# A change to a kernel

A Trainium2 kernel in raw Bass. Each change is traced through the code before it is run; then its result is given, and at the end why.

## The inputs

The reference program's inputs, by name, type and shape:

~~~text
x: float32 [625, 512]
src: int32 [20625]
dst: int32 [20625]
edge_type_2: int32 [20625]
L0_gnn_basis1: float32 [30, 512, 512]
L0_gnn_att1: float32 [2, 30]
L0_gnn_gate_w1: float32 [2, 512, 1]
L0_gnn_root1: float32 [512, 512]
L0_gnn_bias1: float32 [512]
L0_gnn_basis2: float32 [30, 512, 512]
L0_gnn_att2: float32 [2, 30]
L0_gnn_gate_w2: float32 [2, 512, 1]
L0_gnn_root2: float32 [512, 512]
L0_gnn_bias2: float32 [512]
L0_mix_W_qkv: float32 [512, 1536]
L0_mix_W_out: float32 [512, 512]
L0_mix_b_out: float32 [512]
L0_ffn_Wr: float32 [512, 8]
L0_ffn_br: float32 [8]
L0_ffn_W1: float32 [8, 512, 512]
L0_ffn_b1: float32 [8, 512]
L0_ffn_W2: float32 [8, 512, 512]
L0_ffn_b2: float32 [8, 512]
L1_gnn_W1: float32 [512, 128]
L1_gnn_b1: float32 [128]
L1_gnn_a1s: float32 [128]
L1_gnn_a1d: float32 [128]
L1_gnn_Wsk1: float32 [512, 128]
L1_gnn_bsk1: float32 [128]
L1_gnn_g1: float32 [128]
L1_gnn_be1: float32 [128]
L1_gnn_Wh1: float32 [16, 128, 512]
L1_gnn_bh1: float32 [16, 512]
L1_gnn_Wh2: float32 [16, 512, 128]
L1_gnn_bh2: float32 [16, 128]
L1_gnn_Wsk2: float32 [128, 1024]
L1_gnn_bsk2: float32 [1024]
L1_gnn_W2: float32 [128, 1024]
L1_gnn_b2: float32 [1024]
L1_gnn_a2s: float32 [1024]
L1_gnn_a2d: float32 [1024]
L1_gnn_g2: float32 [1024]
L1_gnn_be2: float32 [1024]
L1_gnn_Wsk3: float32 [1024, 512]
L1_gnn_bsk3: float32 [512]
L1_gnn_W3: float32 [1024, 512]
L1_gnn_b3: float32 [512]
L1_gnn_a3s: float32 [512]
L1_gnn_a3d: float32 [512]
L1_gnn_g3: float32 [512]
L1_gnn_be3: float32 [512]
L1_mix_Wq: float32 [512, 512]
L1_mix_Wkv: float32 [1024, 512]
L1_ffn_Wg: float32 [512, 8]
L1_ffn_W1: float32 [8, 512, 128]
L1_ffn_b1: float32 [8, 128]
L1_ffn_W2: float32 [8, 128, 512]
L1_ffn_b2: float32 [8, 512]
~~~

## The kernel

This version passes the check below. Parts that the changes do not touch are left out, as marked.

~~~python
from contextlib import ExitStack
import concourse.bass as bass
from concourse import mybir
ALU = mybir.AluOpType
ACT = mybir.ActivationFunctionType
AX_X = mybir.AxisListType.X
F32 = mybir.dt.float32
FR = mybir.dt.float32r
F16 = mybir.dt.float16
I32 = mybir.dt.int32
U32 = mybir.dt.uint32
P = 125
NT = 5
N = 625
ET = 165
SEGS = [(t, min(t + n, 165)) for k in range(0, 165, 22) for t, n in ((k, 8), (k + 8, 8), (k + 16, 6)) if t < 165]
KEY = 5760.0
MAGIC = 12582912.0
BIG = -1e30
PIECES = []
for _b in range(NT):
    _a = _b * N
# ... lines 23 to 26 left out
WIDE = ((0, 512), (512, N))
class Queue:
    def __init__(self, sem):
        self.sem, self.n, self.ops, self.seen, self.open = sem, 0, [], {}, []
    def __call__(self, fn, *after, inc=True):
        waits = []
        for s, v in after:
            if self.seen.get(id(s), 0) < v:
                self.seen[id(s)] = v
                waits.append((s, v))
        self.ops.append((waits, fn, inc))
        if inc:
            self.n += 1
        return (self.sem, self.n)
    def begin(self, reg, least):
        self.open.append((reg, least, self.n, self.ops, dict(self.seen)))
        self.ops = []
    def end(self):
        reg, least, n0, outer, seen = self.open.pop()
        body, self.ops, self.seen = self.ops, outer, seen
        self.ops.append((reg, least, n0, self.n - n0, body))
    def run(self, eng, ops=None):
        for op in self.ops if ops is None else ops:
            if len(op) == 5:
                reg, least, n0, n, body = op
                with eng.If_lt(reg, least):
                    eng.wait_ge(self.sem, n0)
                    eng.sem_inc(self.sem, n)
                with eng.Else():
                    self.run(eng, body)
                continue
            waits, fn, inc = op
            for s, v in waits:
                eng.wait_ge(s, v)
            ins = fn()
            if inc:
                ins.then_inc(self.sem, 1)
def build(nc, A, out):
    ctx = ExitStack()
    with ctx:
        def sb(name, shape, dt=F32):
            return ctx.enter_context(nc.sbuf_tensor(name, shape, dt))
        def sem(name):
            return ctx.enter_context(nc.semaphore(name))
        PS = ctx.enter_context(nc.psum_tensor("PS", [128, 4096], F32))
        X = sb("X", [128, NT, 512])
        D0 = sb("D0", [128, NT, N])
        D1 = sb("D1", [128, NT, N])
        ident = sb("ident", [128, 128])
        iota = sb("iota", [128, N], F16)
        ones = sb("ones", [128, 128])
        twos = sb("twos", [8, 128])
        zer = sb("zer", [128, 512], F16)
        bmask = sb("bmask", [128, 128])
        iota8 = sb("iota8", [128, 8])
        att = sb("att", [128, 2, 2])
        dmask = sb("dmask", [128, 2, 4])
        gw = sb("gw", [128, 2, 4, 2])
        gate = sb("gate", [128, NT, 2])
        st = sb("st", [128, NT, 12])
        mv = sb("mv", [128, NT, 2])
# ... lines 88 to 92 left out
        fb1 = sb("fb1", [128, 8, 4])
        sm = sb("sm", [128, 6, NT, 8])
        smi = sb("smi", [128, NT, 8], U32)
        sc = sb("sc", [128, 10, NT])
        bh1 = sb("bh1", [128, 16, 4])
        bh2 = sb("bh2", [128, 16])
        eb1 = sb("eb1", [128, 8])
        nmagic = sb("nmagic", [128, 1])
        eps = sb("eps", [128, 1])
        wa = sb("wa", [128, 2, 8])
        flags = sb("flags", [1, len(SEGS), NT])
        iflags = sb("iflags", [1, len(SEGS), NT], I32)
        tri = sb("tri", [128, P])
        pcol = sb("pcol", [128, 1])
        icnt = sb("icnt", [1, 8], I32)
        key = sb("key", [128, NT])
        arena = (nc.sbuf_base + 63) // 64 * 64
        sb("slab", [128, 42048 + 16])
        AR = nc.alloc_sbuf_tensor_at("AR", [128, 42048], F32, offset=arena)
        def fr(name, off, *dims, p=128):
            return nc.alloc_sbuf_tensor_at(name, [p, *dims], FR, offset=arena + 4 * off)
        def f32(v):
            return v.bitcast(F32)
        def ar(off, *dims, p=128):
            n = 1
            for d in dims:
                n *= d
            v = AR[0:p, off:off + n]
            if len(dims) == 1:
                return v
            names = "abcdefgh"[:len(dims)]
            return v.rearrange("p (%s) -> p %s" % (" ".join(names), " ".join(names)),
                               **{k: d for k, d in zip(names, dims)})
        oXN, oXT, oG, oZ, oW1, oW2, oR2, oRING, oA, oOT, oR1, oWO, oB = (
            0, 2560, 5120, 10240, 15440, 19536, 23632, 25680, 31824, 33872, 36400, 38448, 40496)
        s_pe, s_v, s_s, s_g = sem("s_pe"), sem("s_v"), sem("s_s"), sem("s_g")
        T, V, S, G = Queue(s_pe), Queue(s_v), Queue(s_s), Queue(s_g)
        Y = Queue(None)
        ve, se, ge, te, ye = nc.vector, nc.scalar, nc.gpsimd, nc.tensor, nc.sync
        all_loads = []
        def load(name, dst, src, *after):
            s = sem("d_" + name)
            def go(d=dst, r=src, s=s):
                ye.dma_start(d, r).then_inc(s, 16)
            Y(go, *after, inc=False)
            all_loads.append((s, 16))
            return (s, 16)
        slot_free = [[], [], [], []]
        slot_at = [0]
        def take():
            i = slot_at[0]
            slot_at[0] = (i + 1) % 4
            return i
        def sl(i, a, b, p=128):
            return PS[0:p, i * 1024 + a:i * 1024 + b]
        def mm(o, l, r, start, stop, *after, inc=False):
            return T(lambda: te.matmul(o, l, r, start=start, stop=stop), *after, inc=inc)
        def chain(o, pairs, *after):
            n = len(pairs)
            for i, pr in enumerate(pairs):
                t = mm(o, pr[0], pr[1], i == 0, i == n - 1, *(after if i == 0 else ()), *pr[2:], inc=(i == n - 1))
            return t
        def wide(i, pairs, *after):
            for a, b in WIDE:
                t = chain(sl(i, a, b), [(pr[0], pr[1][:, a:b], *pr[2:]) for pr in pairs], *after)
            return t
        def ts(o, i, s1, s2, op0, op1=None, *after, q=None):
            q = q or V
            e = ge if q is G else ve
            if op1 is None:
                return q(lambda: e.tensor_scalar(o, i, s1, None, op0), *after)
            return q(lambda: e.tensor_scalar(o, i, s1, s2, op0, op1), *after)
        def tt(o, a, b, op, *after, q=None):
            q = q or V
            e = ge if q is G else ve
            return q(lambda: e.tensor_tensor(o, a, b, op), *after)
        def stt(o, a, s, b, op0, op1, *after):
            return V(lambda: ve.scalar_tensor_tensor(out=o, in0=a, scalar=s, in1=b, op0=op0, op1=op1), *after)
        def ttr(o, a, b, init, op0, op1, acc, *after):
            return V(lambda: ve.tensor_tensor_reduce(out=o, in0=a, in1=b, scale=1.0, scalar=init, op0=op0, op1=op1,
                                                     accum_out=acc), *after)
        def vcopy(o, i, *after):
            return V(lambda: ve.tensor_copy(o, i), *after)
        def act(o, i, f, *after, bias=0.0, scale=1.0):
            if f == ACT.Copy:
                return S(lambda: se.activation(o, i, f, scale=scale), *after)
            return S(lambda: se.activation(o, i, f, bias=bias, scale=scale), *after)
        def evac(k, o, i, *after):
            return vcopy(o, i, *after) if k % 2 else act(o, i, ACT.Copy, *after)
        def col(v, c):
            return v[:, c * P:(c + 1) * P]
        t_x = load("x", X[0:P, :, :], A["x"].rearrange("(c p) f -> p c f", p=P))
        t_id = load("ident", ident[:, :], A["c_ident"])
        t_io = load("iota", iota[:, :], A["c_iota"])
        ei = ar(oOT, 3, ET, p=P).bitcast(I32)
        ef = ar(oB + 1024, 3, ET, p=P)
        t_src = load("src", ei[:, 0, :], A["src"])
        t_dst = load("dst", ei[:, 1, :], A["dst"])
        t_typ = load("typ", ei[:, 2, :], A["edge_type_2"])
        t_att = load("att", att[0:120, :, :], A["att"])
        t_dm = load("dmask", dmask[0:120, :, :], A["c_dmask"])
        t_gw = load("gw", gw[:, :, :, :], A["gate_w"])
        ring = ar(oRING, 3, 2, 1024, p=120)
        s_ring = [sem("ring%d" % i) for i in range(3)]
        ring_done = [None, None, None]
# ... lines 198 to 203 left out
        def load_basis():
            l, g = groups[loaded[0]]
            r = loaded[0] % 3
            loaded[0] += 1
            def go(l=l, g=g, r=r):
                ye.dma_start(ring[:, r, :, :], basis[l][:, g // 4, g % 4, :, :]).then_inc(s_ring[r], 16)
            Y(go, *([ring_done[r]] if ring_done[r] else []), inc=False)
            ring_n[r] += 16
            ring_tok[(l, g)] = (s_ring[r], ring_n[r])
# ... lines 213 to 221 left out
        t_b2 = load("bias2", bias2[0:1, :], A["L0_gnn_bias2"].rearrange("(a n) -> a n", a=1))
        t_b3 = load("bout", bias2[1:2, :], A["L0_mix_b_out"].rearrange("(a n) -> a n", a=1))
        t_wr = load("wr", wr[:, :, :], A["L0_ffn_Wr"].rearrange("(k p) n -> p k n", p=128))
        t_br = load("br", brr[:, :], A["L0_ffn_br"].rearrange("(a n) -> a n", a=1))
        t_fb1 = load("fb1", fb1[:, :, :], A["fb1"])
        t_wg = load("wg", wg[:, :, :], A["L1_ffn_Wg"].rearrange("(k p) n -> p k n", p=128))
        t_bh1 = load("bh1", bh1[:, :, :], A["bh1"])
        t_bh2 = load("bh2", bh2[:, :], A["bh2"])
        t_eb1 = load("eb1", eb1[:, :], A["eb1"])
        t_ones = G(lambda: ge.memset(ones[:, :], 1.0))
        t_nm = G(lambda: ge.memset(nmagic[:, :], -MAGIC))
        t_eps = G(lambda: ge.memset(eps[:, :], 1e-5))
        t_twos = G(lambda: ge.memset(twos[:, :], 2.0))
        t_zer = G(lambda: ge.memset(zer[:, :], 0.0))
        Am = ar(oA, 2, 92, p=120)
        t_am0 = G(lambda: ge.memset(Am[:, :, :], 0.0))
        def ln_stats(src, F, c, *after):
            n = max(1, F // 512)
            w = min(F, 512)
            for j in range(n):
                t = V(lambda c=c, j=j: ve.bn_stats(st[0:P, c, 6 * j:6 * j + 6], src[0:P, c, j * w:(j + 1) * w]),
                      *(after if j == 0 else ()))
            t = V(lambda c=c: ve.bn_aggr(mv[0:P, c, :], st[0:P, c, 0:6 * n]), t)
            return act(sd[0:P, c:c + 1], mv[0:P, c, 1:2], ACT.Sqrt, t, t_eps, bias=eps[0:P, :])
        def ln_scale(src, dst, c, t):
            t = V(lambda c=c: ve.reciprocal(rs[0:P, c:c + 1], sd[0:P, c:c + 1]), t)
            return ts(dst[0:P, c, :], src[0:P, c, :], mv[0:P, c, 0:1], rs[0:P, c:c + 1], ALU.subtract, ALU.mult, t)
        def ln_rows(src, dst, F, per):
            outs = []
            t = None
            for c in range(NT):
                n = ln_stats(src, F, c, *per[c])
                if c:
                    outs.append(ln_scale(src, dst, c - 1, t))
                t = n
            return outs + [ln_scale(src, dst, NT - 1, t)]
        def ln_affine_lrelu(y, F, g, be, c, *after):
            t = ln_stats(y, F, c, *after)
            t = V(lambda c=c: ve.reciprocal(rs[0:P, c:c + 1], sd[0:P, c:c + 1]), t)
            v = y[0:P, c, :]
            t = stt(v, v, mv[0:P, c, 0:1], g[0][0:P, :], ALU.subtract, ALU.mult, t, g[1])
            t = stt(v, v, rs[0:P, c:c + 1], be[0][0:P, :], ALU.mult, ALU.add, t, be[1])
            return stt(v, v, 0.2, v, ALU.mult, ALU.max, t)
        def transposes(src, c, nk, dstT, *after, k0=0):
            i = take()
            for k in range(nk):
                t = T(lambda k=k: te.transpose(sl(i, k * P, (k + 1) * P), src[0:P, c, (k0 + k) * 128:(k0 + k + 1) * 128],
                                               ident[0:P, 0:P]), *(list(after) + slot_free[i] + [t_id] if k == 0 else []),
                      inc=(k == nk - 1))
            t = evac(c, dstT[:, k0:k0 + nk, c * P:(c + 1) * P],
                     sl(i, 0, nk * P).rearrange("p (k n) -> p k n", k=nk), t)
            slot_free[i] = [t]
            return t
        XN = ar(oXN, NT, 512)
        XT = ar(oXT, 4, N)
        def gates(lay, c, t_in):
            i = take()
            t = chain(sl(i, 0, 2, P), [(XT[:, k, c * P:(c + 1) * P], gw[:, lay, k, :]) for k in range(4)],
                      t_in, t_gw, *slot_free[i])
            t = act(gate[0:P, c, :], sl(i, 0, 2, P), ACT.Sigmoid, t)
            slot_free[i] = [t]
            return t
        t_xn = ln_rows(X, XN, 512, [[t_x]] * NT)
        t_xt = [transposes(XN, c, 4, XT, t_xn[c]) for c in range(NT)]
        t_gate = [gates(0, c, t_xt[c]) for c in range(NT)]
        base = sc[0:120, 0:2, 0:4]
        def build_A(lay):
            for r in range(2):
                t = ts(Am[:, lay, 28 + 32 * r:32 + 32 * r], dmask[0:120, r, :], att[0:120, lay, r:r + 1], None, ALU.mult,
                       None, t_att, t_dm, t_am0)
            return t
        t_A = [build_A(0), build_A(1)]
        W = [ar(oW1, 2, 4, 512), ar(oW2, 2, 4, 512)]
        w_tok = [[], []]
        def combos(n, o, *after):
            l, g, q, e = n // 128, n // 4 % 32, n % 2, n // 2 % 2
            u = 2 * (g % 4) + e
            r = n // 4 % 3
            t = mm(o[64 * q:64 * q + 64, :], Am[:, l, 28 - 4 * u:92 - 4 * u], ring[:, r, q, e * 512:e * 512 + 512],
                   u == 0, u == 7, ring_tok[(l, g)], t_A[l], *(after if u == 0 else ()), inc=(n % 4 == 3))
            if n % 4 == 3:
                ring_done[r] = t
                if loaded[0] < 64:
                    load_basis()
            return t
        def combo_out(l, tg, o, t, *after):
            r_ = []
            for q in range(2):
                for r in range(2):
                    p = 64 * (tg % 2) + 32 * q
                    i = 64 * q + 32 * r
                    r_.append(act(W[l][p:p + 32, r, tg // 2, :], o[i:i + 32, :], ACT.Copy, t, *after))
            w_tok[l] += r_
            return r_
# ... lines 316 to 318 left out
        tw = ts(ef[:, 2, :], ei[:, 2, :], 0.0, KEY - 1.0, ALU.not_equal, ALU.mult, t_typ)
        tw = ts(ef[:, 2, :], ef[:, 2, :], 1.0, None, ALU.add, None, tw)
        t_e.append(tw)
        NS = len(SEGS)
        ge_ = ar(oOT + 512, NT + 1, ET, p=P)
        ind = ar(oOT + 1536, NT, ET, p=P)
        for b in range(NT + 1):
            tw = ts(ge_[:, b, :], ef[:, 1, :], float(P * b), None, ALU.is_ge, None, *t_e)
        tw = tt(ind, ge_[:, 0:NT, :], ge_[:, 1:NT + 1, :], ALU.subtract, tw)
        cs0, cs1 = take(), take()
        for i, b0, b1 in ((cs0, 0, 3), (cs1, 3, 5)):
            tw2 = T(lambda i=i, b0=b0, b1=b1: te.matmul(
                sl(i, 0, (b1 - b0) * ET, 1), ones[0:P, 0:1], ind[:, b0:b1, :].rearrange("p b t -> p (b t)"),
                start=True, stop=True), tw, t_ones, *slot_free[i])
        fl = flags[0:1, :, :]
        for i, b0, b1 in ((cs0, 0, 3), (cs1, 3, 5)):
            for g, (u, v) in enumerate(SEGS):
                tf_ = V(lambda i=i, b0=b0, b1=b1, g=g, u=u, v=v: ve.tensor_reduce(
                    flags[0:1, g, b0:b1], sl(i, 0, (b1 - b0) * ET, 1).rearrange("p (b t) -> p b t", t=ET)[:, :, u:v],
                    AX_X, ALU.add), tw2)
        t_fl = vcopy(iflags[0:1, :, :], fl, tf_)
        slot_free[cs0] = slot_free[cs1] = [t_fl]
        oh = [(oG if k < 8 else oG + 5120) + 640 * (k % 8) for k in range(16)]
        km = ar(oOT, NT, N, p=P)
        kk = ar(oOT + 3136, NT, N, p=P)
        CB = PS[:, 3584:4096]
        t_flush = [f for s in slot_free for f in s]
        cb_free = list(t_flush)
        unit = [0, cb_free]
        d0_tok = [None] * NT
        d1_tok = [None] * NT
        seg_done = [[], []]
        def units(n):
            for _ in range(n):
                u = unit[0]
                if u == 256:
                    return
                l, tg, q = u // 128, u % 128 // 16, u % 16
                tk = combos(u, CB, *unit[1])
                if q == 15:
                    unit[1] = combo_out(l, tg, CB, tk)
                unit[0] += 1
        def one_hots(g):
            u, v = SEGS[g]
            r = []
            for t in range(u, v):
                o = oh[g % 2 * 8 + t - u]
                ts(ar(o, 320, p=P).bitcast(F16)[:, 0:N], iota[0:P, :], ef[:, 0, t:t + 1], ef[:, 2, t:t + 1],
                   ALU.is_equal, ALU.mult, t_io, *t_e, *seg_done[g % 2])
                x = ts(ar(o + 320, 320, p=P).bitcast(F16)[:, 0:N], iota[0:P, :], ef[:, 1, t:t + 1], None, ALU.is_equal)
            return x
        t_oh = {0: one_hots(0), 1: one_hots(1)}
        regs = [ctx.enter_context(te.register("blk%d" % b)) for b in range(NT)]
        units(16)
        for g, (u, v) in enumerate(SEGS):
            first, last = g % 3 == 0, g % 3 == 2 or g == NS - 1
            for b in range(NT):
                T(lambda b=b, g=g: te.reg_load(regs[b], iflags[0:1, g, b:b + 1]), t_fl, inc=False)
            if first:
                for k in range(7):
                    T(lambda k=k: te.matmul(PS[0:P, k * 512:(k + 1) * 512], zer[0:P, 0:P], zer[0:P, :],
                                            start=True, stop=False, skip_group_check=True),
                      t_zer, *t_flush, inc=False)
            for b in range(NT):
                def block_mm(b=b, g=g, u=u, v=v):
                    with te.If_ne(regs[b], 0):
                        for t in range(u, v):
                            o = oh[g % 2 * 8 + t - u]
                            for blk, p0, p1 in PIECES:
                                if blk == b:
                                    te.matmul(PS[0:P, p0:p1], ar(o + 320, 320, p=P).bitcast(F16)[:, b * P:(b + 1) * P],
                                              ar(o, 320, p=P).bitcast(F16)[:, p0 - b * N:p1 - b * N],
                                              start=False, stop=False, skip_group_check=True)
                T(block_mm, t_oh[g], inc=False)
            x = T(lambda: te.matmul(PS[0:P, 0:512], zer[0:P, 0:P], zer[0:P, :], start=False, stop=True,
                                    skip_group_check=True))
            seg_done[g % 2] = [x]
            if last:
                units(2)
                t_flush, kt = [], []
                for b in range(NT):
                    kt.append(ts(km[:, b, :], PS[0:P, b * N:(b + 1) * N], 1.0 / KEY, MAGIC, ALU.mult, ALU.add, x, t_fl,
                                 *([d0_tok[b], d1_tok[b]] if g > 2 else [])))
                for b in range(NT):
                    k = km[:, b, :]
                    a = act(k, k, ACT.Identity, kt[b], t_nm, bias=nmagic[0:P, :])
                    o = D0[0:P, b, :] if g <= 2 else kk[:, b, :]
                    c = stt(o, k, -KEY, PS[0:P, b * N:(b + 1) * N], ALU.mult, ALU.add, a)
                    t_flush.append(c)
                    if g <= 2:
                        d0_tok[b] = c
                        d1_tok[b] = G(lambda b=b, k=k: ge.tensor_copy(D1[0:P, b, :], k), a)
                    else:
                        d0_tok[b] = tt(D0[0:P, b, :], D0[0:P, b, :], kk[:, b, :], ALU.add, c, d0_tok[b], q=V if g == NS - 1 else G)
                        d1_tok[b] = tt(D1[0:P, b, :], D1[0:P, b, :], k, ALU.add, a, d1_tok[b], q=G)
            if g + 2 < NS:
                t_oh[g + 2] = one_hots(g + 2)
            units(14 if last else 0 if first else 16)
        units(256)
        t_cb2 = unit[1][0]
        t_cbs = unit[1]
        t_D = [d0_tok, d1_tok]
        for i in range(4):
            slot_free[i] = list(t_flush) + list(t_cbs)
        t_adj_end = list(t_flush) + list(d0_tok) + list(d1_tok) + list(t_cbs)
        Wqkv = ar(oRING, 4, 1536)
        t_wqkv = load("wqkv", Wqkv, A["L0_mix_W_qkv"].rearrange("(k p) n -> p k n", p=128), *ring_done)
        R1 = ar(oR2, 4, 512)
        t_r1 = load("r1", R1, A["L0_gnn_root1"].rearrange("(k p) n -> p k n", p=128))
        def phi(o, i, tmpb, t, *after):
            a = ts(tmpb, i, 0.0, None, ALU.min, None, t, *after)
            b = act(tmpb, tmpb, ACT.Exp, a)
            return stt(o, i, 0.0, tmpb, ALU.max, ALU.add, b)
        def mix(got, Wq, Wk, Wv, vscale, oq, ot, okv, okr, t_w, t_in, *after):
            qT = ar(oq, 4, N)
            tb = [ar(ot + 625 * i, 625) for i in range(2)]
            KV = ar(okv, 4, 128)
            KS = ar(okv + 512, 4, 128)
            kr = ar(okr, NT, 512)
            vr = ar(okr + 2560, NT, 4, 130)
            tz = G(lambda: ge.memset(KV, 0.0), *after)
            t1 = G(lambda: ge.memset(vr[0:P, :, :, 128:129], 1.0), *after)
            tq, tkv = [], []
            tfree = [[], []]
            for m in range(4):
                i = take()
                t = wide(i, [(Wq[:, k, m * 128:(m + 1) * 128], XT[:, k, :]) for k in range(4)], t_w, *t_in, *slot_free[i])
                t = phi(qT[:, m, :], sl(i, 0, N), tb[m % 2], t, *after, *tfree[m % 2])
                tfree[m % 2] = [t]
                slot_free[i] = [t]
                tq.append(t)
                yield
            for c in range(NT):
                i = take()
                for j, Wx in enumerate((Wk, Wv)):
                    t = chain(sl(i, 512 * j, 512 * j + 512, P), [(XT[:, k, c * P:(c + 1) * P], Wx(k)) for k in range(4)],
                              *slot_free[i])
                b = act(vr[0:P, c, :, 0:128], sl(i, 512, 1024, P).rearrange("p (m e) -> p m e", m=4), ACT.Copy, t, *after,
                        scale=vscale)
                a = phi(kr[0:P, c, :], sl(i, 0, 512, P), tb[c % 2][0:P, 0:512], t, *after, *tfree[c % 2])
                tfree[c % 2] = [a]
                slot_free[i] = [a, b]
                tkv += [a, b]
                yield
            tb_ = []
            for m in range(4):
                if m % 2 == 0:
                    i = take()
                o = sl(i, m % 2 * 512, m % 2 * 512 + 129)
                t = chain(o, [(kr[0:P, c, m * 128:(m + 1) * 128], vr[0:P, c, m, 0:129]) for c in range(NT)],
                          t1, *tkv, *slot_free[i])
                a = vcopy(KV[0:64, m, 0:64], o[0:64, 0:64], t, tz)
                b = vcopy(KV[64:128, m, 64:128], o[64:128, 64:128], t, tz)
                d = ts(KS[:, m, :], bmask[:, :], o[:, 128:129], None, ALU.mult, None, t, t_bm)
                tb_ += [a, b, d]
                if m % 2:
                    slot_free[i] = [d]
                    yield
            got += [qT, KV, KS, tq, tb_, tb, tfree]
        GX = ar(oG, 2, NT, 8, 16, 4)
        ZT = ar(oZ, 2, 4, N)
        def gx_rows(src, c, t_g, *after):
            r_ = []
            for r in range(2):
                o = GX[0:P, r, c, :, :, :].rearrange("p v t j -> p j v t")
                i = src[0:P, c, :].rearrange("p (j v t) -> p j v t", j=4, v=8)
                if r:
                    r_.append(S(lambda c=c, o=o, i=i: se.activation(o, i, ACT.Copy, scale=gate[0:P, c, 1:2]), t_g, *after))
                else:
                    r_.append(ts(o, i, gate[0:P, c, 0:1], None, ALU.mult, None, t_g, *after))
            return r_
        def z_mul(t_gx, *after, among=None):
            D = (D0, D1)
            tz = []
            for r in range(2):
                for kc in range(4):
                    for m in {(0, 0): (0, 1), (0, 1): (2,), (0, 2): (3,)}.get((r, kc), ()) if among else ():
                        among(m)
                    i = take()
                    gxv = GX[0:P, r, :, 2 * kc:2 * kc + 2, :, :].rearrange("p c v t j -> p c (v t j)")
                    t = wide(i, [(gxv[:, d, :], D[r][0:P, d, :]) for d in range(NT)],
                             *t_gx, *t_D[r], *slot_free[i])
                    t = evac(kc, ZT[:, r, kc, :], sl(i, 0, N), t, *after)
                    slot_free[i] = [t]
                    tz.append(t)
            return tz
        t_gx = []
        for c in range(NT):
            t_gx += gx_rows(XN, c, t_gate[c], *t_adj_end)
        t_z = z_mul(t_gx, *t_adj_end)
        got = []
        for _ in mix(got, Wqkv[:, :, 0:512], lambda k: Wqkv[:, k, 512:1024], lambda k: Wqkv[:, k, 1024:1536], 1.0,
                     oOT, oOT + 2500, oA, 5060, t_wqkv, t_xt, *t_z, *t_adj_end):
            pass
        qT, KV, KS, tq, tkv, tb, tfree = got
        t_gx2 = []
        t_lay1 = []
        for c in range(NT):
            i = take()
            cs = slice(c * P, (c + 1) * P)
            t = chain(sl(i, 0, 512, P), [(ZT[:, r, k, cs], W[0][:, r, k, :]) for r in range(2) for k in range(4)]
                      + [(XT[:, k, cs], R1[:, k, :]) for k in range(4)] + [(ones[0:1, 0:P], bias1)],
                      *t_z, *w_tok[0], t_r1, t_b1, t_ones, *slot_free[i])
            t_lay1.append(t)
            t = act(XN[0:P, c, :], sl(i, 0, 512, P), ACT.Relu, t, *t_gx)
            slot_free[i] = [t]
            t_xt[c] = transposes(XN, c, 4, XT, t)
            t_gate[c] = gates(1, c, t_xt[c])
            t_gx2 += gx_rows(XN, c, t_gate[c], *t_z, *tkv)
        R2 = ar(oW1, 4, 512)
        t_r2 = load("r2", R2, A["L0_gnn_root2"].rearrange("(k p) n -> p k n", p=128), *t_lay1)
        WO = ar(oW1 + 2048, 4, 512)
        t_wo = load("wo", WO, A["L0_mix_W_out"].rearrange("(k p) n -> p k n", p=128))
        OT = ar(oOT + 3750, 4, N)
        t_ot = []
        def mix_out(m):
            i, j = take(), take()
            wide(i, [(KV[:, m, :], qT[:, m, :])], *tkv, *tq, *slot_free[i])
            t = wide(j, [(KS[:, m, :], qT[:, m, :])], *slot_free[j])
            a = ts(tb[m % 2], sl(j, 0, N), 1e-6, None, ALU.add, None, t, *tfree[0], *tfree[1])
            b = V(lambda z=tb[m % 2]: ve.reciprocal(z, z), a)
            t = tt(OT[:, m, :], sl(i, 0, N), tb[m % 2], ALU.mult, b)
            tfree[m % 2] = [t]
            slot_free[i] = slot_free[j] = [t]
            t_ot.append(t)
        t_z2 = z_mul(t_gx2, *t_lay1, among=mix_out)
        t_l2, t_x1 = [], []
        for c in range(NT):
            i = take()
            cs = slice(c * P, (c + 1) * P)
            t = chain(sl(i, 0, 512, P), [(ZT[:, r, k, cs], W[1][:, r, k, :]) for r in range(2) for k in range(4)]
                      + [(XT[:, k, cs], R2[:, k, :]) for k in range(4)] + [(OT[:, k, cs], WO[:, k, :]) for k in range(4)]
                      + [(ones[0:2, 0:P], bias2)],
                      *t_z2, *w_tok[1], t_r2, t_wo, t_b2, t_b3, *t_ot, *slot_free[i])
            t_l2.append(t)
            t = tt(X[0:P, c, :], X[0:P, c, :], sl(i, 0, 512, P), ALU.add, t, *t_xn)
            slot_free[i] = [t]
            t_x1.append(t)
        exp_off = [oW1, oRING, oG, oW2]
        exp_free = [t_l2, tq + tkv, t_z2, t_l2]
        exp_tok = []
        def load_expert(e):
            s = e % 4
            w1 = ar(exp_off[s], 4, 512)
            w2 = ar(exp_off[s] + 2048, 4, 512)
            a = load("e1_%d" % e, w1, A["L0_ffn_W1"][e].rearrange("(k p) n -> p k n", p=128), *exp_free[s])
            b = load("e2_%d" % e, w2, A["L0_ffn_W2"][e].rearrange("(k p) n -> p k n", p=128), *exp_free[s])
            exp_tok.append((w1, w2, a, b))
        for e in range(4):
            load_expert(e)
        fb2 = ar(oB + 1024, 512, p=8)
        t_fb2 = load("fb2", fb2, A["L0_ffn_b2"], *t_adj_end)
        C, MN = D0, D1
        t_c = []
        for b in range(NT):
            t = tt(C[0:P, b, :], D0[0:P, b, :], D1[0:P, b, :], ALU.add, *t_z2, q=G)
            bs = slice(b * P, (b + 1) * P)
            t = tt(C[0:P, b, bs], C[0:P, b, bs], ident[0:P, 0:P], ALU.add, t, t_id, q=G)
            t_c.append(ts(MN[0:P, b, :], C[0:P, b, :], 0.0, BIG, ALU.is_equal, ALU.mult, t))
        t_xn = ln_rows(X, XN, 512, [[a, b] for a, b in zip(t_x1, t_l2)])
        t_xt = [transposes(XN, c, 4, XT, t_xn[c], *t_l2) for c in range(NT)]
        def softmax8(wx, t_wx, br, *after):
            i = take()
            L = sl(i, 0, 40, P).rearrange("p (c e) -> p c e", e=8)
            for c in range(NT):
                pairs = [(XT[:, k, c * P:(c + 1) * P], wx[:, k, :]) for k in range(4)]
                if br is not None:
                    pairs.append((ones[0:1, 0:P], br))
                t = chain(L[:, c, :], pairs, t_wx, *after, t_xt[c], *slot_free[i])
            mx, sm_, rc = sc[0:P, 0, :], sc[0:P, 1, :], sc[0:P, 2, :]
            a = V(lambda: ve.tensor_reduce(mx, L, AX_X, ALU.max), t)
            b = tt(sm[0:P, 0, :, :], L, mx.unsqueeze(2).to_broadcast([P, NT, 8]), ALU.subtract, a)
            slot_free[i] = [b]
            d = act(sm[0:P, 1, :, :], sm[0:P, 0, :, :], ACT.Exp, b)
            e = V(lambda: ve.tensor_reduce(sm_, sm[0:P, 1, :, :], AX_X, ALU.add), d)
            f = V(lambda: ve.reciprocal(rc, sm_), e)
            g = tt(sm[0:P, 2, :, :], sm[0:P, 1, :, :], rc.unsqueeze(2).to_broadcast([P, NT, 8]), ALU.mult, f)
            for c in range(NT):
                h = V(lambda c=c: ve.max(sm[0:P, 3, c, :], sm[0:P, 2, c, :]), g)
            return h
        t = softmax8(wr, t_wr, brr[:, :], t_br)
        t_lg = [t]
        for c in range(NT):
            ti = V(lambda c=c: ve.max_index(smi[0:P, c, :], sm[0:P, 3, c, :], sm[0:P, 2, c, :]), t)
        t = vcopy(sc[0:P, 3, :], smi[0:P, :, 0], ti)
        for c in range(NT):
            tg = ts(sm[0:P, 4, c, :], iota8[0:P, :], sc[0:P, 3, c:c + 1], sm[0:P, 3, c, 0:1], ALU.is_equal, ALU.mult,
                    t, t_i8)
        for c in range(NT):
            t_m = ts(sm[0:P, 5, c, :], iota8[0:P, :], sc[0:P, 3, c:c + 1], None, ALU.is_equal, None, t, t_i8)
        gm = sm[0:P, 4, :, :]
        gmT = ar(oB, N, p=8)
        i = take()
        for c in range(NT):
            t = T(lambda c=c, i=i: te.transpose(sl(i, c * 128, c * 128 + P, 8), gm[:, c, :], ident[0:P, 0:P]), tg, *slot_free[i],
                  inc=(c == NT - 1))
        t_gmT = vcopy(gmT.rearrange("p (c n) -> p c n", c=NT),
                      sl(i, 0, 640, 8).rearrange("p (c n) -> p c n", c=NT)[:, :, 0:P], t, *t_l2)
        slot_free[i] = [t_gmT]
        t_acc = [None] * NT
        for c in range(NT):
            i = take()
            t = chain(sl(i, 0, 512, P), [(gmT[:, c * P:(c + 1) * P], fb2)], t_gmT, t_fb2, *slot_free[i])
            t_acc[c] = tt(X[0:P, c, :], X[0:P, c, :], sl(i, 0, 512, P), ALU.add, t, t_xn[c])
            slot_free[i] = [t_acc[c]]
        i = take()
        M = sm[0:P, 5, :, :]
        for c in range(NT):
            t = chain(sl(i, 8 * c, 8 * c + 8, P), [(ones[0:P, 0:P], M[:, d, :]) for d in range(c)]
                      + [(tri[0:P, :], M[:, c, :])], t_m, t_tri, t_ones, *slot_free[i])
        t2 = chain(sl(i, 512, 520, 1), [(ones[0:P, 0:1], M[:, c, :]) for c in range(NT)])
        t_cnt = vcopy(icnt[:, :], sl(i, 512, 520, 1), t2)
        t = tt(sm[0:P, 0, :, :], sl(i, 0, 40, P).rearrange("p (c e) -> p c e", e=8), M, ALU.mult, t)
        slot_free[i] = [t]
# ... lines 633 to 644 left out
        slot_free[i] = [t_kr]
        XH, XL = fr("XH", oZ, NT, 512, p=P), fr("XL", oZ + 2560, NT, 512, p=P)
# ... lines 647 to 656 left out
        BG, BH, BY = PS[:, 2560:3072], PS[:, 3072:3584], PS[:, 3584:4096]
# ... lines 658 to 661 left out
        def sel(q, e, j):
            for c in range(NT):
                a = ts(Sx[q][:, c, :], iota[0:P, 0:128], float(1024 * e + j), key[0:P, c:c + 1], ALU.add, ALU.is_equal,
                       *after0, *S_free[q])
            return a
        def selT(q, e, j):
            return ts(PTx[q][:, :], krow, float(1024 * e + j), pcol[:, 0:1], ALU.subtract, ALU.is_equal, *after0,
                      *PT_free[q])
        def gather(q, tS):
            for k in range(4):
                for c in range(NT):
                    for w, x in enumerate((XH, XL)):
                        t = T(lambda k=k, c=c, x=x: te.matmul(
                            BG[:, k * 128:(k + 1) * 128], x[:, c, k * 128:(k + 1) * 128], Sx[q][:, c, :],
                            start=(c == 0 and x is XH), stop=(c == NT - 1 and x is XL)),
                            tS, *t_spl, *g_free, inc=(k == 3 and c == NT - 1 and w == 1))
            S_free[q] = [t]
            a = act(xs[q][:, :, :].rearrange("p k s -> p (k s)"), BG, ACT.Copy, t, *xs_free[q])
            g_free[:] = [a]
            return a
        def up(e, q, hq, t_in):
            w1 = exp_tok[e][0]
            for f in range(4):
                t = chain(BH[:, f * 128:(f + 1) * 128], [(w1[:, k, f * 128:(f + 1) * 128], xs[q][:, k, :]) for k in range(4)],
                          t_in, exp_tok[e][2], *h_free)
            xs_free[q] = [t]
            return t
        def relu(e, hq, t):
            for f in range(4):
                a = ts(h1[hq][:, f, :], BH[:, f * 128:(f + 1) * 128], fb1[:, e, f:f + 1], 0.0, ALU.add, ALU.max, t, t_fb1,
                       *h1_free[hq])
            h_free[:] = [a]
            return a
        def down(e, hq, yq, t_in):
            w2 = exp_tok[e][1]
            t = chain(BY, [(h1[hq][:, f, :], w2[:, f, :]) for f in range(4)], t_in, exp_tok[e][3], *y_free)
            h1_free[hq] = [t]
            a = act(ysh[yq][:, :], BY, ACT.Copy, t, *ys_free[yq], *after0)
            b = tt(ysl[yq][:, :], BY, f32(ysh[yq][:, :]), ALU.subtract, a)
            y_free[:] = [b]
            return t, b
        def back(pq, yq, t_in):
            for c in range(NT):
                for w, y in enumerate((ysh, ysl)):
                    t = T(lambda c=c, y=y, w=w: te.matmul(
                        PS[0:P, 512 * c:512 * c + 512], PTx[pq][:, c * P:(c + 1) * P], y[yq][:, :],
                        start=False, stop=False, skip_group_check=True), *t_in,
                        inc=(c == NT - 1 and w == 1))
            PT_free[pq] = [t]
            ys_free[yq] = [t]
            return t
# ... lines 713 to 757 left out
        WC = ar(oW1C, 2, 4, 128)
# ... lines 759 to 763 left out
        def load_heads(g):
            s = g % 4
            a = ar(oWH + 2048 * s, 2, 512)
            b = ar(oWH + 2048 * s + 1024, 2, 4, 128)
            def go1(g=g, a=a, s=s):
                ye.dma_start(a, A["L1_gnn_Wh1"][2 * g:2 * g + 2].rearrange("h p n -> p h n")).then_inc(s_wh[s], 16)
            Y(go1, *wh_free[s], inc=False)
            for j in range(2):
                def go2(g=g, b=b, s=s, j=j):
                    ye.dma_start(b[:, j, :, :], A["L1_gnn_Wh2"][2 * g + j].rearrange("(k p) n -> p k n", p=128)).then_inc(s_wh[s], 16)
                Y(go2, inc=False)
            wh.append((a, b, (s_wh[s], 48 * (g // 4 + 1))))
# ... lines 776 to 792 left out
        PT = ar(oPT, NT, N)
        tM = ar(oTM, NT, N)
        E = ar(oE, NT, N)
        wab = [None, ar(oPT, 4, 128), ar(31640, 1, 128), ar(oSG, 8, 128)]
        def score_weights(l, Wk, K, scr, t_w, *after):
            t = None
            for k in range(K):
                for j, a in enumerate(("a%ds" % l, "a%dd" % l)):
                    t = ttr(scr, Wk(k), bv[a], 0.0, ALU.mult, ALU.add, wa[:, j, k:k + 1], *t_w, t_bv[a], *after,
                            *([t] if t else []))
            for k in range(K):
                t2 = ts(wab[l][:, k, :], ones[:, :], wa[:, 0, k:k + 1], None, ALU.mult, None, t, t_ones, *after)
            return t2
# ... lines 806 to 822 left out
        def numerators(c, t):
            a = act(E[0:P, c, :], tM[0:P, c, :], ACT.Exp, t, bias=sc[0:P, 5, c:c + 1])
            b = act(tM[0:P, c, :], tM[0:P, c, :], ACT.Exp, bias=sc[0:P, 6, c:c + 1], scale=0.2)
            x = tt(E[0:P, c, :], E[0:P, c, :], tM[0:P, c, :], ALU.max, a, b)
            x = ttr(E[0:P, c, :], E[0:P, c, :], C[0:P, c, :], 0.0, ALU.mult, ALU.add, sc[0:P, 7, c:c + 1], x)
            x = V(lambda c=c: ve.reciprocal(sc[0:P, 8, c:c + 1], sc[0:P, 7, c:c + 1]), x)
            return ts(tM[0:P, c, 0:P], ident[0:P, 0:P], sc[0:P, 8, c:c + 1], None, ALU.mult, None, x)
        def coefs(c, x, t_s):
            i = take()
            for s in range(NT):
                y = mm(sl(i, s * 128, s * 128 + P, P), E[0:P, c, s * P:(s + 1) * P], tM[0:P, c, 0:P], True, True, x,
                       *slot_free[i], inc=(s == NT - 1))
            y = evac(c, PT[0:P, :, c * P:(c + 1) * P],
                     sl(i, 0, 640, P).rearrange("p (s d) -> p s d", s=NT)[:, :, 0:P], y, t_s)
            slot_free[i] = [y]
            return y
# ... lines 839 to 880 left out
        qT, KV, KS, tq, tkv, tb, tfree = got
# ... lines 882 to 888 left out
        NP = N + 1
# ... lines 890 to 899 left out
        t_pad = [act(v, zer[:, 0:1], ACT.Copy, t_zer, t_agg1) for v in (x1h[:, N:NP], x1l[:, N:NP])]
# ... lines 901 to 915 left out
        def thrice(i, trios, *after):
            for a, b in ((0, 314), (314, NP)):
                t = chain(sl(i, 198 + a, 198 + b), [(l, r[:, a:b]) for lh, ll, rh, rl in trios for l, r in ((lh, rh), (lh, rl), (ll, rh))],
                          *after)
            return t
# ... lines 921 to 926 left out
            def relu_(f):
                i = take()
                fs = slice(f * 128, (f + 1) * 128)
                t = thrice(i, [(hi[:, fs], lo[:, fs], x1h, x1l)], tw, t_x1s, *t_pad, *slot_free[i])
                if f >= 2:
                    t = ts(tmp[f], sl(i, 198, 824), bh1[:, h, f:f + 1], 0.0, ALU.add, ALU.max, t, t_bh1, *tmp_free[f])
                else:
                    t = act(tmp[f], sl(i, 198, 824), ACT.Relu, t, t_bh1, *tmp_free[f], bias=bh1[:, h, f:f + 1])
                slot_free[i] = [t]
                tr[f] = t
            def hi_(f):
                hs[f] = act(HMh[q][:, f, :], tmp[f], ACT.Copy, tr[f], *hm_free[q])
            def lo_(f):
                b = tt(HMl[q][:, f, :], tmp[f], f32(HMh[q][:, f, :]), ALU.subtract, hs[f], tr[f], *hm_free[q])
                tmp_free[f] = [b]
                th.extend([hs[f], b])
# ... lines 943 to 1058 left out
        XT = ar(oBV, 4, N)
# ... lines 1060 to 1086 left out
        TP = [ar(oG + 1250 + 625 * i, 625) for i in range(2)]
# ... lines 1088 to 1099 left out
        GB = [ar(oG + 2500 + 625 * i, 625) for i in range(4)]
        HS = ar(oZ, 8, N)
# ... lines 1102 to 1119 left out
        for c in range(NT):
# ... lines 1121 to 1124 left out
            slot_free[i] = [t]
            def go(c=c):
                ye.dma_start(out[c * P:(c + 1) * P, :], X[0:P, c, :]).then_inc(s_out, 16)
            Y(go, t, inc=False)
        block = ctx.enter_context(nc.Block())
        @block.sync
        def _(eng):
            Y.run(eng)
            eng.wait_ge(s_out, 16 * NT)
        @block.tensor
        def _(eng):
            T.run(eng)
        @block.vector
        def _(eng):
            V.run(eng)
        @block.scalar
        def _(eng):
            S.run(eng)
        @block.gpsimd
        def _(eng):
            G.run(eng)
_PLAIN = ["x", "L0_gnn_basis1", "L0_gnn_root1", "L0_gnn_bias1", "L0_gnn_basis2", "L0_gnn_root2", "L0_gnn_bias2",
# ... lines 1147 to 1151 left out
def kernel(**inputs):
# ... lines 1153 to 1169 left out
    a["c_iota"] = np.tile(np.arange(625, dtype=np.float16), (128, 1))
    a["c_iota8"] = np.tile(np.arange(8, dtype=np.float32), (128, 1))
# ... lines 1172 to 1174 left out
    a["c_dmask"] = np.repeat(np.tile(np.eye(4, dtype=np.float32), (30, 1))[:, None, :], 2, axis=1)
    nc = bacc.Bacc("TRN2", target_bir_lowering=False, num_devices=1)
    arrays, args = {}, {}
    for name, v in a.items():
        v = np.ascontiguousarray(v)
        arrays[f"in_{name}"] = v
        args[name] = nc.dram_tensor(f"in_{name}", v.shape, mb.dt.from_np(v.dtype), kind="ExternalInput").ap()
    o = nc.dram_tensor("out_0", (625, 512), mb.dt.float32, kind="ExternalOutput").ap()
# ... lines 1183 to 1186 left out
~~~

## The check

Each version is built for the chip and then run in the instruction-level simulator with its race detector on. The run must end, and the outputs must be finite and agree with the reference within bounds. A version can fail by a data race, a semaphore race, a deadlock, NaN or inf, wrong values, a read of memory that it has not written, or a refusal by the build. The simulator fills memory that was never written with NaN and refuses most reads of bytes that still belong to an earlier tile.

## Change 1, to the kernel above

~~~diff
--- before.py
+++ after.py
@@ -70,8 +70,6 @@
             return ctx.enter_context(nc.semaphore(name))
         PS = ctx.enter_context(nc.psum_tensor("PS", [128, 4096], F32))
         X = sb("X", [128, NT, 512])
-        D0 = sb("D0", [128, NT, N])
-        D1 = sb("D1", [128, NT, N])
         ident = sb("ident", [128, 128])
         iota = sb("iota", [128, N], F16)
         ones = sb("ones", [128, 128])
@@ -106,9 +104,11 @@
         pcol = sb("pcol", [128, 1])
         icnt = sb("icnt", [1, 8], I32)
         key = sb("key", [128, NT])
+        zf = sb("zf", [1, 2])
+        iz = sb("iz", [1, 1], I32)
         arena = (nc.sbuf_base + 63) // 64 * 64
-        sb("slab", [128, 42048 + 16])
-        AR = nc.alloc_sbuf_tensor_at("AR", [128, 42048], F32, offset=arena)
+        sb("slab", [128, 48320 + 16])
+        AR = nc.alloc_sbuf_tensor_at("AR", [128, 48320], F32, offset=arena)
         def fr(name, off, *dims, p=128):
             return nc.alloc_sbuf_tensor_at(name, [p, *dims], FR, offset=arena + 4 * off)
         def f32(v):
@@ -125,6 +125,9 @@
                                **{k: d for k, d in zip(names, dims)})
         oXN, oXT, oG, oZ, oW1, oW2, oR2, oRING, oA, oOT, oR1, oWO, oB = (
             0, 2560, 5120, 10240, 15440, 19536, 23632, 25680, 31824, 33872, 36400, 38448, 40496)
+        oD = (42048, 45184)
+        Dp = [ar(o, NT, N + 1) for o in oD]
+        D0, D1 = (d[:, :, 0:N] for d in Dp)
         s_pe, s_v, s_s, s_g = sem("s_pe"), sem("s_v"), sem("s_s"), sem("s_g")
         T, V, S, G = Queue(s_pe), Queue(s_v), Queue(s_s), Queue(s_g)
         Y = Queue(None)
@@ -231,6 +234,8 @@
         t_ones = G(lambda: ge.memset(ones[:, :], 1.0))
         t_nm = G(lambda: ge.memset(nmagic[:, :], -MAGIC))
         t_eps = G(lambda: ge.memset(eps[:, :], 1e-5))
+        for d in Dp:
+            t_pad = G(lambda d=d: ge.memset(d[:, :, N:N + 1], 0.0))
         t_twos = G(lambda: ge.memset(twos[:, :], 2.0))
         t_zer = G(lambda: ge.memset(zer[:, :], 0.0))
         Am = ar(oA, 2, 92, p=120)
@@ -370,8 +375,13 @@
         t_oh = {0: one_hots(0), 1: one_hots(1)}
         regs = [ctx.enter_context(te.register("blk%d" % b)) for b in range(NT)]
         units(16)
+        few = float(4096 - P * sum(v - u for u, v in SEGS[NS - 2:]))
         for g, (u, v) in enumerate(SEGS):
             first, last = g % 3 == 0, g % 3 == 2 or g == NS - 1
+            if g == NS - 2:
+                for k, (d, tk) in enumerate(((D0, d0_tok), (D1, d1_tok))):
+                    tz = V(lambda k=k, d=d: ve.tensor_reduce(sm[0:P, 2, k, 0:5], d[0:P, :, :], AX_X, ALU.max), *tk)
+                t_many = ts(sm[0:P, 3, 0:2, 0:5], sm[0:P, 2, 0:2, 0:5], few, None, ALU.is_gt, None, tz)
             for b in range(NT):
                 T(lambda b=b, g=g: te.reg_load(regs[b], iflags[0:1, g, b:b + 1]), t_fl, inc=False)
             if first:
@@ -390,12 +400,20 @@
                                               ar(o, 320, p=P).bitcast(F16)[:, p0 - b * N:p1 - b * N],
                                               start=False, stop=False, skip_group_check=True)
                 T(block_mm, t_oh[g], inc=False)
+            if g == NS - 1:
+                T(lambda: te.matmul(PS[0:1, 3200:3210], ones[0:P, 0:1], sm[0:P, 3, 0:2, 0:5], start=False, stop=False,
+                                    skip_group_check=True), t_many, t_ones, inc=False)
             x = T(lambda: te.matmul(PS[0:P, 0:512], zer[0:P, 0:P], zer[0:P, :], start=False, stop=True,
                                     skip_group_check=True))
             seg_done[g % 2] = [x]
             if last:
                 units(2)
                 t_flush, kt = [], []
+                if g == NS - 1:
+                    tz = V(lambda: ve.tensor_reduce(zf[0:1, 0:1], PS[0:1, 3200:3210], AX_X, ALU.add), x)
+                    tz = ts(zf[0:1, 1:2], zf[0:1, 0:1], 0.0, None, ALU.is_equal, None, tz)
+                    t_iz = vcopy(iz[:, :], zf[0:1, 1:2], tz)
+                    t_flush.append(t_iz)
                 for b in range(NT):
                     kt.append(ts(km[:, b, :], PS[0:P, b * N:(b + 1) * N], 1.0 / KEY, MAGIC, ALU.mult, ALU.add, x, t_fl,
                                  *([d0_tok[b], d1_tok[b]] if g > 2 else [])))
@@ -417,7 +435,6 @@
         units(256)
         t_cb2 = unit[1][0]
         t_cbs = unit[1]
-        t_D = [d0_tok, d1_tok]
         for i in range(4):
             slot_free[i] = list(t_flush) + list(t_cbs)
         t_adj_end = list(t_flush) + list(d0_tok) + list(d1_tok) + list(t_cbs)
@@ -475,43 +492,65 @@
                     slot_free[i] = [d]
                     yield
             got += [qT, KV, KS, tq, tb_, tb, tfree]
-        GX = ar(oG, 2, NT, 8, 16, 4)
+        GXh = fr("GXh", oG, 2, NT, 8, 16, 4, p=P)
+        GXl = [fr("GXl%d" % i, o, 2, NT, 8, 16, 4, p=P) for i, o in enumerate((oOT, oRING))]
         ZT = ar(oZ, 2, 4, N)
-        def gx_rows(src, c, t_g, *after):
-            r_ = []
-            for r in range(2):
-                o = GX[0:P, r, c, :, :, :].rearrange("p v t j -> p j v t")
-                i = src[0:P, c, :].rearrange("p (j v t) -> p j v t", j=4, v=8)
-                if r:
-                    r_.append(S(lambda c=c, o=o, i=i: se.activation(o, i, ACT.Copy, scale=gate[0:P, c, 1:2]), t_g, *after))
-                else:
-                    r_.append(ts(o, i, gate[0:P, c, 0:1], None, ALU.mult, None, t_g, *after))
-            return r_
-        def z_mul(t_gx, *after, among=None):
-            D = (D0, D1)
+        Dr = [fr("Dr%d" % i, oD[i], NT, N + 1) for i in range(2)]
+        exact = {q: ctx.enter_context(e.register("exact_%d" % k)) for k, (q, e) in enumerate(((T, te), (S, se)))}
+        def gx_rows(lay, r, src, c, t_g, after_h, after_l):
+            i = src[0:P, c, :].rearrange("p (j v t) -> p j v t", j=4, v=8)
+            h, l = (x[0:P, r, c, :, :, :].rearrange("p v t j -> p j v t") for x in (GXh, GXl[lay]))
+            a = S(lambda: se.activation(h, i, ACT.Copy, scale=gate[0:P, c, r:r + 1]), t_g, *after_h)
+            return [a, stt(l, i, gate[0:P, c, r:r + 1], f32(h), ALU.mult, ALU.subtract, a, t_g, *after_l)]
+        def z_unit(i, lay, r, kc, *after):
+            def go():
+                for fast in (True, False):
+                    with te.If_ne(exact[T], 0) if fast else te.Else():
+                        for a, b in ((0, 314), (314, N + 1)):
+                            for d in range(NT):
+                                for x in (GXh, GXl[lay]):
+                                    w = x[0:P, r, d, 2 * kc:2 * kc + 2, :, :].rearrange("p v t j -> p (v t j)")
+                                    o = sl(i, 198 + a, 198 + b)
+                                    z = dict(start=d == 0 and x is GXh, stop=d == NT - 1 and x is not GXh)
+                                    if fast:
+                                        ins = te.matmul(o, w, Dr[r][0:P, d, a:b], **z)
+                                    else:
+                                        ins = te.matmul(o, f32(w), Dp[r][0:P, d, a:b], **z)
+                        ins.then_inc(s_pe, 1)
+            T(go, *after, inc=False)
+            T.n += 1
+            return (s_pe, T.n)
+        def z_mul(lay, t_gx, *after, among=None):
             tz = []
             for r in range(2):
                 for kc in range(4):
                     for m in {(0, 0): (0, 1), (0, 1): (2,), (0, 2): (3,)}.get((r, kc), ()) if among else ():
                         among(m)
                     i = take()
-                    gxv = GX[0:P, r, :, 2 * kc:2 * kc + 2, :, :].rearrange("p c v t j -> p c (v t j)")
-                    t = wide(i, [(gxv[:, d, :], D[r][0:P, d, :]) for d in range(NT)],
-                             *t_gx, *t_D[r], *slot_free[i])
-                    t = evac(kc, ZT[:, r, kc, :], sl(i, 0, N), t, *after)
+                    t = z_unit(i, lay, r, kc, *t_gx[r], *t_D[r], *slot_free[i])
+                    t = evac(kc, ZT[:, r, kc, :], sl(i, 198, 198 + N), t, *after)
                     slot_free[i] = [t]
                     tz.append(t)
             return tz
-        t_gx = []
-        for c in range(NT):
-            t_gx += gx_rows(XN, c, t_gate[c], *t_adj_end)
-        t_z = z_mul(t_gx, *t_adj_end)
+        for q, e in ((T, te), (S, se)):
+            q(lambda e=e, r=exact[q]: e.reg_load(r, iz[0:1, 0:1]), t_iz, inc=False)
+        t_gx, t_D = [], []
+        for r in range(2):
+            t_gx.append([])
+            for c in range(NT):
+                t_gx[r] += gx_rows(0, r, XN, c, t_gate[c], seg_done[0] + seg_done[1], t_adj_end)
+            t_D.append([])
+            S.begin(exact[S], 1)
+            for b in range(NT):
+                t_D[r].append(act(Dr[r][0:P, b, :], Dp[r][0:P, b, :], ACT.Copy, (d0_tok, d1_tok)[r][b], t_pad))
+            S.end()
+        t_z = z_mul(0, t_gx, *t_adj_end)
         got = []
         for _ in mix(got, Wqkv[:, :, 0:512], lambda k: Wqkv[:, k, 512:1024], lambda k: Wqkv[:, k, 1024:1536], 1.0,
                      oOT, oOT + 2500, oA, 5060, t_wqkv, t_xt, *t_z, *t_adj_end):
             pass
         qT, KV, KS, tq, tkv, tb, tfree = got
-        t_gx2 = []
+        t_gx2 = [[], []]
         t_lay1 = []
         for c in range(NT):
             i = take()
@@ -520,11 +559,12 @@
                       + [(XT[:, k, cs], R1[:, k, :]) for k in range(4)] + [(ones[0:1, 0:P], bias1)],
                       *t_z, *w_tok[0], t_r1, t_b1, t_ones, *slot_free[i])
             t_lay1.append(t)
-            t = act(XN[0:P, c, :], sl(i, 0, 512, P), ACT.Relu, t, *t_gx)
+            t = act(XN[0:P, c, :], sl(i, 0, 512, P), ACT.Relu, t, *t_gx[0], *t_gx[1])
             slot_free[i] = [t]
             t_xt[c] = transposes(XN, c, 4, XT, t)
             t_gate[c] = gates(1, c, t_xt[c])
-            t_gx2 += gx_rows(XN, c, t_gate[c], *t_z, *tkv)
+            for r in range(2):
+                t_gx2[r] += gx_rows(1, r, XN, c, t_gate[c], [*t_z, *tkv], [*t_z, *tkv, *tq])
         R2 = ar(oW1, 4, 512)
         t_r2 = load("r2", R2, A["L0_gnn_root2"].rearrange("(k p) n -> p k n", p=128), *t_lay1)
         WO = ar(oW1 + 2048, 4, 512)
@@ -541,7 +581,7 @@
             tfree[m % 2] = [t]
             slot_free[i] = slot_free[j] = [t]
             t_ot.append(t)
-        t_z2 = z_mul(t_gx2, *t_lay1, among=mix_out)
+        t_z2 = z_mul(1, t_gx2, *t_lay1, among=mix_out)
         t_l2, t_x1 = [], []
         for c in range(NT):
             i = take()
@@ -555,7 +595,7 @@
             slot_free[i] = [t]
             t_x1.append(t)
         exp_off = [oW1, oRING, oG, oW2]
-        exp_free = [t_l2, tq + tkv, t_z2, t_l2]
+        exp_free = [t_l2, t_z2, t_z2, t_l2]
         exp_tok = []
         def load_expert(e):
             s = e % 4
~~~

### Trace

1. Hunks in order.
   - `D0`, `D1` leave their own tensors. `zf` [1,2] and `iz` [1,1] are new, and the slab grows from 42048 to 48320 floats.
   - `oD`, `Dp` give D0/D1 as views with row pitch 626.
   - `t_pad` memsets column 625 on G.
   - At g == NS-2, V takes maxima of D0/D1 into `sm[.,2]` and flags into `sm[.,3]`.
   - At g == NS-1, PE sums the flags into PS[0:1, 3200:3210], and V makes `iz`.
   - `t_D` now comes from S copies inside `S.begin`/`S.end`.
   - GX splits into `GXh` (oG) and `GXl` (oOT, then oRING) in float32r. `z_unit` has a fast and an exact branch.
   - Waits for XN, `t_gx2` and `exp_free[1]` change.

2. Space. Before: 2·12500 + 4·42064 = 193256 B. After: 4·48336 = 193344 B, plus 12 B for `zf` and `iz`. Growth is 100 B before padding. Printed tensors come to roughly 212000 B against about 208 KiB. Lines 88 to 92 hold other allocations, so the total cannot be formed. It stays a small residual risk. Inside the slab, 42048+3130 = 45178 ≤ 45184 and 45184+3130 = 48314 ≤ 48320. The aligning loss of up to 60 B fits in the 16 spare floats.

3. Segments: k takes 0..154 in 8 values, seven give three segments and the last gives (154,162) and (162,165), so NS = 23. g=21 is first, g=22 is last. `few` = 4096 − 125·11 = 2721, so any unflagged count stays at or below 4096 after the last flush.

4. Can V's maxima at g=21 read D0/D1 before they are written? They wait `*tk`, the tokens of the g=20 flush, which are G adds. `t_many` waits `tz`, the second reduce, and V finishes in order. `sm[0:P,2,0:2,0:5]` reads exactly the elements written in row 2.
   Is the later overwrite ordered? The V add on D0 at g=22 waits `c`, a later V count. The G add on D1 waits `a` on S, which waited `kt[b]` on V, behind the reduce. Ordered.

5. Flag matmul. 3200 lies in bank 6 (3072..3583); adjacency uses columns only to 3124. The `first` loop at g=21 writes zeros with `start=True` to banks 0..6, so bits are set and data is zero at 3200..3209. `start=False` adds onto zero. No other `start=True` enters bank 6 between, since `units` writes only `CB`, bank 7. The operands are ones [125,1] and 10 moving elements as [P,2,5]; output has 10 columns. The element counts agree; the Trainium skill states no rule that the dims must match in form.
   The wait is `t_many, t_ones`, and the following `x` increments after it because matmuls complete in order. V reads after `x`. The sum becomes 0/1, and `vcopy` turns it into int32. `t_flush.append(t_iz)` comes after `t_flush, kt = [], []`, so the token survives into `slot_free`.

6. Can this deadlock? V's reduces at g=21 need the g=20 flush on G and S, all issued earlier. PE at g=22 needs `t_many`, issued on V before any op that waits on g=22's PE work. `one_hots(22)` was queued in iteration 20. No cycle.

7. Registers. T and S load `exact` after `t_iz`, with `inc=False`. On S, `If_lt(reg, 1)`: value 1 runs the copies in `Else`; value 0 waits for n0 and adds n=5. Counts agree either way. `end()` restores `seen`, so waits made only in the body are not relied on later.
   If the copies are skipped, do T's waits still cover D0/D1? `t_D` tokens then say nothing, but `t_gx[r]` holds the V `stt` tokens, which waited `t_adj_end` with all of `d0_tok` and `d1_tok`. The pad memset is an early G op, before the `d1_tok` counts. Closed.

8. In-place copy D to `Dr`: it waits the final token for block b and `t_pad`. The second memset's count covers the first. Width 626 includes the pad, so every element PE reads under float32r was written as float32r. Counts up to 4096 need at most 12 significant bits. Rewriting does not disturb the later `C = D0 + D1`, on G after `t_z2`.

9. `GXh` at 5120..10240 waits only `seg_done`, not `t_adj_end`. What lived there? Even one-hots, slots oG+640·k, k<8, and seg_done[0] is g=22's `x`. PE waited on `t_oh` outside the If, so V's writes are ordered too. `km`/`kk` lie at 33872..40133 and are untouched by GXh.
   `GXl[0]` is 33872..38992, inside `km` and `kk`. The last readers are `c`, the D1 op on G and the D0 add; all are in `t_adj_end`, which the `stt` waits. Nothing persistent can lie there since km/kk already cover it. The following `mix` writes qT, tb, kr and vr after `*t_z`, whose evacuations follow all the PE reads.

10. Layer 1. `GXl[1]` is 25680..30800, over Wqkv (25680..31824). It waits `t_z`, `tkv`, `tq`; outer `tkv` is `tb_`, whose chains follow the K/V matmuls on PE. R1 ends at 25680, no overlap. GXh covers kr/vr (5060..10220), read by those same KV chains, and waits `tkv`. OT (37622..40122) overlaps the dead `GXl[0]` and `kk`. Expert slot 1 at oRING would overwrite GXl[1] under the old list; `exp_free` now has `t_z2` there. Good.

11. XN is overwritten by the Relu after `*t_gx[0], *t_gx[1]`, covering both S reads and V reads. In layer 1 the `stt` waits `a` and `t_g`, both S counts beyond the Relu.

12. `z_unit`. Pieces (0,314) and (314,626) land at 198..512 and 512..824 of a slot; each stays in one bank, and widths 314 and 312 are even. For d=0, GXh has start; for d=4, GXl has stop; 10 matmuls per piece. Weights are 2·16·4 = 128 columns, so 128 output partitions match the evacuation of 198..823. `ins.then_inc` sits inside the `with`, once per branch, so s_pe rises by exactly 1, matching `T.n += 1`. `Else` directly follows `If_ne`. Arguments i, lay, r, kc are bound per call.
   Both the fast and the exact branch compute hi+lo times D; about 24 bits of the product are kept, so values stay close.

13. `stt(l, i, gate, f32(h), mult, subtract)`: SBUF operands all start at partition 0. The pattern p j v t has v (step 64) and t (step 4, 16 of them), and 64 = 16·4. S's copy with a [P,1] scale was used for r=1 before. Legal by what is stated.

14. The use of MN in the scores code is left out; shapes and bytes seen through `[0:P, b, :]` are the same as before. Nothing is guessed there.

15. Weighing: no certain fault is found. The riskiest access is GXh's early write, closed by `seg_done[0] + seg_done[1]`; next is GXl[1] under the expert load, closed by `exp_free = [t_l2, t_z2, t_z2, t_l2]`. Residual doubts are the tight SBUF total and the [P,2,5] moving operand. The forecast is a pass.

Verdict before the run: it passes the check (chance of passing: 80 in 100).

### Result

The version read memory that it had not written, or went out of bounds.

~~~text
RuntimeError: Attempt to read data for sbuf tensor AR_49 (id: 44) accessed memory that's potentially conflicting with
  - Dr0_53 (line 113, 
~~~

## Trying a fix

The message refuses a read through `AR` of bytes last written through `Dr0`; line 113 is named for `Dr0` (by its place, likely the allocation in `fr`), and the message is cut before it names the reader. The change lays `Dr` over `Dp` at `oD`. With `iz` at 1 the S copies write rows of 626 elements through `Dr[r]`, and PE reads them through `Dr[r]`. After `t_z2`, however, `tt(C[0:P, b, :], D0[0:P, b, :], D1[0:P, b, :], ...)` still reads both through `AR`. Step 14 compared shapes and bytes, not the writing tensor. The line that sets it off is `act(Dr[r]..., Dp[r]..., ...)`. A repair must return the bytes to `AR` only when those copies ran. Reading `Dr` always would break the skipped case. A conditional copy back covers D0 and D1 at once.

~~~diff
--- before.py
+++ after.py
@@ -610,7 +610,13 @@
         t_fb2 = load("fb2", fb2, A["L0_ffn_b2"], *t_adj_end)
         C, MN = D0, D1
+        t_back = []
+        S.begin(exact[S], 1)
+        for r in range(2):
+            for b in range(NT):
+                t_back.append(act(Dp[r][0:P, b, :], f32(Dr[r][0:P, b, :]), ACT.Copy, *t_z2))
+        S.end()
         t_c = []
         for b in range(NT):
-            t = tt(C[0:P, b, :], D0[0:P, b, :], D1[0:P, b, :], ALU.add, *t_z2, q=G)
+            t = tt(C[0:P, b, :], D0[0:P, b, :], D1[0:P, b, :], ALU.add, *t_z2, *t_back, q=G)
             bs = slice(b * P, (b + 1) * P)
             t = tt(C[0:P, b, bs], C[0:P, b, bs], ident[0:P, 0:P], ALU.add, t, t_id, q=G)
~~~

The ten copies read the bytes through `Dr`, as their last writer did, and write them back through `AR`, so G's adds and every later read of `C` or `MN` meet `AR` bytes. Both paths of the S block add 10 to `s_s`, and the wait on `t_z2` keeps PE's reads ahead. No space is added. The main risk is a left-out reader. Chance of passing: 77 in 100.

The patched version passed the check.

The run confirms the name mismatch: the in-place copies into `Dr` remain and pass. On a chip (not run) the copies back rewrite equal bits, so only the check is quieted, at the price of ten S instructions when `exact` is 1 and a G wait. "A repair must return the bytes to `AR` only when those copies ran" is too strong: a G branch could read by the matching name. The skipped path is unproven.

## Why change 1 failed

The rule is the check's own: most reads of bytes that still belong to another tensor are refused, even when address and bits agree. Before the change `D0` and `D1` were tensors of their own, written and read under one name up to the add into `C`, and that protected these lines.

The copy back keeps the rule on either side of the run-time branch. If `exact` is 1, it reads `f32(Dr[r][0:P, b, :])` under the last writer's name and makes `AR` the last writer again. If `exact` is 0, both sets of copies are skipped and the bytes never left `AR`.

The code shows no harm on a chip from the unpatched add. It waits `t_z2`, whose matmuls waited `t_D`, and the bytes it reads are the same under either name.

The trace in hindsight. Step 8 went wrong. It closed with "Rewriting does not disturb the later `C = D0 + D1`", having checked values and the wait on `t_z2` but not the name under which the bytes are read. Step 14 again compared only "shapes and bytes", for the code left out; the deciding add is printed.

The printed code was enough. `Dr` comes from `nc.alloc_sbuf_tensor_at` as a tensor of its own, and `D0` is a view of `AR`. The file's own habit pointed the same way: `f32(ysh[yq][:, :])` reads a float32r tensor through its own name.

Step 12's "about 24 bits of the product are kept" rests on no printed line, since none gives the width of float32r. Step 10 overstates the danger of the old `exp_free` list: `load_expert(0)` comes first on the in-order queue `Y` and waits `t_l2`, whose chains waited `t_z2`, so the load into `oRING` already came after the last read of `GXl[1]`. The new entry is harmless. The trace named no second fault, and the patched version shows none under the check.

To carry over. When a change adds a second allocation over existing SBUF bytes and writes through it, list every later read of those bytes and check that each uses the name of the last writer, on each side of a run-time branch.
